# A change to a kernel

A Trainium2 kernel in raw Bass. Each change is traced through the code before it is run; then its result is given, and at the end why.

## The inputs

From the reference program:

~~~python
kernel_name = 'mk_gnn_ffn_d1_gnn_r16_f12fc8'
~~~

The reference program's inputs, by name, type and shape:

~~~text
x: float32 [6250, 256]
src: int32 [106250]
dst: int32 [106250]
edge_attr_4: float32 [106250, 4]
L0_gnn_mlp_w: float32 [5, 512, 256]
L0_gnn_mlp_b: float32 [5, 256]
L0_gnn_ew1: float32 [5, 1, 128]
L0_gnn_ew2: float32 [5, 3, 128]
L0_gnn_bn_g: float32 [5, 256]
L0_gnn_bn_b: float32 [5, 256]
L0_ffn_Wr: float32 [256, 8]
L0_ffn_W1s: float32 [256, 1024]
L0_ffn_b1s: float32 [1024]
L0_ffn_W2s: float32 [1024, 256]
L0_ffn_b2s: float32 [256]
L0_ffn_W1p: float32 [8, 256, 1024]
L0_ffn_b1p: float32 [8, 1024]
L0_ffn_W2p: float32 [8, 1024, 256]
L0_ffn_b2p: float32 [8, 256]
~~~

## The kernel

This version passes the check below. Parts that the changes do not touch are left out, as marked.

~~~python
from contextlib import ExitStack
import concourse.bass as bass
from concourse import mybir
F32 = mybir.dt.float32
BF16 = mybir.dt.bfloat16
I32 = mybir.dt.int32
ALU = mybir.AluOpType
ACT = mybir.ActivationFunctionType
AX_X = mybir.AxisListType.X
ds = bass.ds
P = 128
K = 4
# ... lines 13 to 19 left out
def build(nc, x, src, dst, attr, mlp_w, mlp_b, ew1, ew2, bn_g, bn_b,
# ... lines 21 to 46 left out
    UN = 7
    US = NT // UN
    ND = 3 * UN
    NG = NT - ND
    FIRST_D = 1
    QT = 6
    NQ = -(-ND // QT)
    CELLS = P * NT * P
    ROOM = CELLS + P
    LOOK = LAGS * WIN
    WIN_MAX = min(E - (P - 1) * WIN - LOOK, E - P * EWIN) // P
    ROUNDS = (6, 10, WIN)
    assert NT == UN * US and US == 7 and WIN_MAX > 0
    assert KD == 2 and (PAD_AT + R) * K <= COLS and MAXG < 256 and REST > 0 and L >= 3
    assert (NT - 1) % 4 == 0 and NT * X <= 512
    rows0 = nc.dram_tensor("rows0", (NP, W0 // 2), I32).ap()
    rows = nc.dram_tensor("rows", (NP, HW), BF16).ap()
    attr_rows = nc.dram_tensor("attr_rows", (P, COLS * A), F32).ap()
    dense = nc.dram_tensor("dense", (ND * ROOM, 1), BF16).ap()
    expert_in = nc.dram_tensor("expert_in", ((MAXB + 1) * TOK, D), F32).ap()
    expert_out = nc.dram_tensor("expert_out", (MAXB * TOK, D), F32).ap()
    with ExitStack() as ctx:
        def sb(name, shape, dt=F32):
            return ctx.enter_context(nc.sbuf_tensor(name, shape, dt))
        def sem(name):
            return ctx.enter_context(nc.semaphore(name))
        bank = ctx.enter_context(nc.psum_tensor("bank", [P, 8, 512], F32))
        feat_t = sb("feat_t", [P, KD, NP])
        resid = sb("resid", [P, NT, D])
        ident = sb("ident", [P, P])
        iota_row = sb("iota_row", [P, P])
        iota_bf = sb("iota_bf", [P, P], BF16)
        dinv = sb("dinv", [P, NT])
        dinv_n = sb("dinv_n", [P, NT])
        zero = sb("zero", [P, 512], BF16)
        ln_stats = sb("ln_stats", [P, NT, 6])
        ln_mv = sb("ln_mv", [P, NT, 2])
        ln_rstd = sb("ln_rstd", [P, NT])
        ln_std = sb("ln_std", [P, NT])
        ln_shift = sb("ln_shift", [P, NT])
        arena = sb("arena", [P, COLS * (2 + A) + 1024])
        src_col = arena[:, 0:COLS].bitcast(I32)
        dst_col = arena[:, COLS:2 * COLS]
        attr_col = arena[:, 2 * COLS:(2 + A) * COLS].rearrange("p (c a) -> p c a", a=A)
        SET = KD * F + KF * D
        sets = sb("sets", [P, 3 * SET + 1024])
        def dense_of(ap):
            return ap.rearrange("p (u c) -> p u c", c=US)[:, :, 1:6:2]
        def gathered_of(ap):
            return ap.rearrange("p (u c) -> p u c", c=US)[:, :, 0:7:2]
        def tile_runs(u):
            yield slice(u * US + 1, u * US + 6, 2), FIRST_D + u * 3, 3
            if u == 0:
                yield slice(0, 1), 0, 1
# ... lines 101 to 106 stand in the diff
                    if first_tile <= t < first_tile + n:
                        return slots.start + (t - first_tile) * (slots.step or 1)
        def x_runs(part):
            a, b = ((0, 4), (4, UN))[part]
            for u in range(a, b):
                for slots, first_tile, n in tile_runs(u):
                    if first_tile + n == NT:
                        slots, n = slice(slots.start, slots.stop - 2, 2), n - 1
                    yield (resid[:, slots, :], x[first_tile * P:(first_tile + n) * P, :].rearrange("(t p) d -> p t d", p=P))
            if part == 1:
                yield resid[0:LAST, NT - 1, :], x[(NT - 1) * P:N, :]
        scatter_at = sets[:, 3 * SET:3 * SET + ND * WIN].bitcast(I32).rearrange("p (i j) -> p i j", j=WIN)
        same = sets[:, 3 * SET + ND * WIN:3 * SET + 2 * ND * WIN].rearrange("p (i j) -> p i j", j=WIN)
        times = sets[:, 3 * SET + 2 * ND * WIN:3 * SET + 2 * ND * WIN + (ND * WIN + 1) // 2].bitcast(BF16)[:, 0:ND * WIN]\
            .rearrange("p (i j) -> p i j", j=WIN)
        high_parts = resid[:, :, :].rearrange("p t d -> p (t d)").bitcast(BF16).rearrange("p (t d) -> p t d", d=2 * D)
        def w1_set(s):
            return sets[:, s * SET:s * SET + KD * F].rearrange("p (k f) -> p k f", k=KD)
        def w2_set(s):
            return sets[:, s * SET + KD * F:(s + 1) * SET].rearrange("p (c d) -> p c d", c=KF)
        staged = [0]
        def stage(n):
            staged[0] += n
            assert staged[0] <= 3 * SET
            return sets[:, staged[0] - n:staged[0]]
        dst_int = stage(COLS).bitcast(I32).rearrange("p (b e) -> p b e", b=CB)
        src_int = stage(COLS).bitcast(I32).rearrange("p (b e) -> p b e", b=CB)
        dst_f = stage(COLS).rearrange("p (b e) -> p b e", b=CB)
        src_f = stage(COLS).rearrange("p (b e) -> p b e", b=CB)
        dst_ii = stage(COLS).bitcast(I32)
        lo_i = src_int.rearrange("p b e -> p (b e)")
        hi_i = dst_int.rearrange("p b e -> p (b e)")
        lo_b = stage(COLS // 2).bitcast(BF16)
        hi_b = stage(COLS // 2).bitcast(BF16)
        hi_half = stage(COLS)
        low_parts = sets[:, 0:NT * D // 2].bitcast(BF16).rearrange("p (t d) -> p t d", d=D)
        assert staged[0] >= NT * D // 2
        attr_in = stage(COLS * A).rearrange("p (b e a) -> p b e a", b=CB, a=A)
        c_lo = stage(CB)
        c_hi = stage(CB)
        tile_at = stage(NT)
        tile_at_end = stage(NT)
        chunk_up = stage(CB)
        chunk_down = stage(CB)
        act_lo = stage(NT * CB).rearrange("p (t b) -> p t b", t=NT)
        act_hi = stage(NT * CB).rearrange("p (t b) -> p t b", t=NT)
        bounds = stage(2 * NT)
        bounds_all = stage(2 * NT)
        first_c, last_c = (stage(NT) for _ in range(2))
        some = stage(NT)
        first_z = stage(NT)
        total = stage(4)
# ... lines 159 to 186 left out
        here = slice(WIN, 2 * WIN)
# ... lines 188 to 255 left out
        def edge_parts(flat, tile, w):
# ... lines 257 to 260 left out
            if w == 1:
                yield flat[0:a].rearrange("(k p e) -> p k e", p=P, e=P), tile[:, 0:full, :]
                yield flat[a:b].rearrange("(p e) -> p e", e=P), tile[0:r, full, :]
                yield flat[b:E].rearrange("(p e) -> p e", p=1), tile[r:r + 1, full, 0:REST]
            else:
                yield (flat[0:a, :].rearrange("(k p e) a -> p k (e a)", p=P, e=P),
                       tile[:, 0:full, :, :].rearrange("p k e a -> p k (e a)"))
                yield (flat[a:b, :].rearrange("(p e) a -> p (e a)", e=P),
                       tile[0:r, full, :, :].rearrange("p e a -> p (e a)"))
                yield (flat[b:E, :].rearrange("(p e) a -> p (e a)", p=1),
                       tile[r:r + 1, full, 0:REST, :].rearrange("p e a -> p (e a)"))
        def turns():
            for b in range(CB):
                yield "dst", b, 0
            for b in range(CB):
                yield "src", b, 0
            for a in range(A):
                for b in range(CB):
                    yield "attr", b, a
        TURNS = list(turns())
# ... lines 281 to 286 left out
        def place_edges(dve, i):
            what, b, a = TURNS[i]
            dve.wait_ge(turned, i + 1)
            col = slice(b * P, (b + 1) * P)
# ... lines 291 to 310 left out
        class Norm:
            def __init__(self, name, banks, rows):
                self.banks = banks
                self.rows = rows
                self.slots = len(banks)
# ... lines 316 to 323 left out
            def turn(self, pe, t, s):
                pe.wait_ge(self.ready, t + 1)
                pe.wait_ge(self.placed, t + 1)
                for k in range(KD):
                    mm = pe.transpose(bank[:, self.banks[s], k * P:(k + 1) * P],
                                      self.rows[:, s, k * P:(k + 1) * P], ident[:])
                mm.then_inc(self.turned, 1)
            def place(self, dve, t, s):
                dve.wait_ge(self.turned, t + (self.slots + 1))
# ... lines 333 to 335 left out
        def tile_pairs(engine, body, rest=0):
# ... lines 337 to 362 left out
        with nc.Block() as block:
            @block.sync
            def _(sp):
# ... lines 366 to 383 left out
                for part in range(2):
                    sp.wait_ge(x_in[part], 16 * len(list(x_runs(part))))
            @block.gpsimd
            def _(pool):
# ... lines 388 to 394 left out
                pool.iota(dense_of(neg_base[:]), [[-3 * P, UN], [-P, 3]], -FIRST_D * P, 0, **imp).then_inc(consts, 1)
                pool.iota(gathered_of(neg_base[:])[:, 1:UN, :], [[-4 * P, UN - 1], [-P, 4]], -(ND + 4) * P, 0, **imp)\
# ... lines 397 to 399 left out
                pool.iota(neg_d[:], [[-P, ND]], -FIRST_D * P, 0, **imp).then_inc(consts, 1)
# ... lines 401 to 414 left out
            def _(dve):
# ... lines 416 to 467 left out
                dve.wait_ge(x_in[0], 16 * len(list(x_runs(0))))
# ... lines 469 to 505 left out
                dve.wait_ge(x_in[1], 16 * len(list(x_runs(1))))
# ... lines 507 to 539 left out
                for u in range(UN):
                    for slots, first_tile, count_t in tile_runs(u):
                        last = dve.tensor_copy(dinv[:, slots], dinv_n[:, first_tile:first_tile + count_t])
# ... lines 543 to 575 left out
            def _(pe):
# ... lines 577 to 588 left out
                def count(t, s):
                    if not isinstance(t, int) or t < NT:
                        first_norm.turn(pe, t, s)
# ... lines 592 to 626 left out
        NPAIR = NT // 2 + 1
# ... lines 628 to 633 left out
        with nc.Block() as block:
            @block.sync
            def _(sp):
# ... lines 637 to 644 left out
                for u in range(UN):
                    sp.wait_ge(row0_lo, (u * US + US + 1) // 2)
                    for slots, first_tile, n in tile_runs(u):
                        to = rows0[first_tile * P:(first_tile + n) * P, :].rearrange("(t p) d -> p t d", p=P)
                        sp.dma_start(to[:, :, 1:1 + D], high_words[:, slots, :]).then_inc(row0_stored, 16)
                        sp.dma_start(to[:, :, 1 + D:W0 // 2], low_words[:, slots, :]).then_inc(row0_stored, 16)
# ... lines 651 to 657 left out
            def _(dve):
# ... lines 659 to 679 left out
                for p in range(NPAIR):
                    if p + 2 < NPAIR:
# ... lines 682 to 763 left out
            def _(act):
# ... lines 765 to 778 left out
                for p in range(NPAIR):
                    middle(p)
                    if p + 2 < NPAIR:
# ... lines 782 to 790 left out
            def _(pe):
                pe.wait_ge(w2_in, 48)
                for p in range(NPAIR):
# ... lines 794 to 824 left out
        NBLOCK = 3 * UN
# ... lines 826 to 847 left out
        NBATCH = 2 * UN
# ... lines 849 to 896 left out
        lane = work(1)
        edge_hot = hot_room[:, 0:EWIN * P].rearrange("p (j n) -> p j n", n=P)
        hi_hot = hot_room[:, EWIN * P:EWIN * (P + NT)].rearrange("p (j h) -> p j h", h=NT)
        def look_bank(i, h):
            return bank[:, (2, 6)[i % 2] + h, 0:HALF_W * NT]
        edge_w_set = sem("edge_w_set")
        edge_made = sem("edge_made")
        edge_v_set = sem("edge_v_set")
        edge_rows_set = sem("edge_rows_set")
        edge_turned = sem("edge_turned")
        edge_t_set = sem("edge_t_set")
        index_ready = sem("index_ready")
        gathered = [sem(f"gathered{r}") for r in range(R)]
        landed = sem("landed")
        hot_in = sem("hot_in")
        lanes_in = sem("lanes_in")
        attr_v = sem("attr_v")
        dense_in = [sem(f"dense_in{part}") for part in range(4)]
        dense_used = sem("dense_used")
        edge_steps = sem("edge_steps")
        take_v = sem("take_v")
        x_back = [sem(f"x_back{i}") for i in range(2)]
        pad_zero = sem("pad_zero")
        group_done = sem("group_done")
        rows_hi = sem("rows_hi")
        rows_mid = sem("rows_mid")
        rows_lo = sem("rows_lo")
        sum_done = sem("sum_done")
        sum_taken = sem("sum_taken")
        sum_turned = sem("sum_turned")
        sum_placed = sem("sum_placed")
        mixed = sem("mixed")
        mix_kept = sem("mix_kept")
        relu_done = sem("relu_done")
        attr_in_ring = sem("attr_in_ring")
        edge_win = sem("edge_win")
        edge_set = sem("edge_set")
        spread_in = sem("spread_in")
        spread_taken = sem("spread_taken")
        spread_far = sem("spread_far")
        spread_used = sem("spread_used")
        picked_v = sem("picked_v")
        edge_parts_in = sem("edge_parts_in")
        edge_summed = sem("edge_summed")
        stats_v = sem("stats_v")
        var_ready = sem("var_ready")
        std_ready = sem("std_ready")
        stats2_v = sem("stats2_v")
        coeffs = sem("coeffs")
        coeffs2 = sem("coeffs2")
        applied = sem("applied")
# ... lines 948 to 954 stand in the diff
            body(0, True, False)
            with engine.Fori(1, L - 1) as l:
                body(l, False, False)
            body(L - 1, False, True)
        def counter(engine, name):
            r = engine.alloc_register(name)
            engine.reg_mov(r, 0)
            return r
        MAX_ALL = L * NT * MAXG
        FILL = 8 * P
        WORD = 1 << 24
        slots_zero = sem("slots_zero")
        with nc.Block() as block:
            @block.sync
            def _(sp):
                quad = counter(sp, "sp_quad")
                steps_h = sp.value_load(plan_h[:, NG + ND:NG + ND + 1], min_val=1, max_val=NT * MAXG)
                def layer(l, first, final):
                    if not final:
                        if not first:
                            sp.wait_ge(edge_made, l)
                            gated(sp)
                        load_w2(sp, l + 1)
                    with placed(sp, mybir.EngineType.SP, 0, steps_h, 0):
                        now = sp.snap(quad, min_val=0, max_val=MAX_ALL)
                        for r in range(R):
                            sp.wait_ge(gathered[r], now * (16 * K) + 16 * K)
                            if not first:
                                gated(sp)
                                sp.wait_ge(hot_in, now * R + (r + 1))
                                gated(sp)
                            sp.sem_inc(landed, 1)
                        sp.reg_add(quad, quad, 1)
                    if final:
                        sp.wait_ge(sum_done, l * NT + (NT - 1))
                        sp.wait_ge(pad_zero, 1)
                        for part in range(2):
                            for to, rows_of in x_runs(part):
                                sp.dma_start(to, rows_of).then_inc(x_back[part], 16)
                        return
# ... lines 995 to 1004 stand in the diff
                sp.sem_inc(landed, R)
                for i in range(ND):
                    at = sp.value_load(starts_i[0:1, i:i + 1], min_val=0, max_val=WIN_MAX * P)
                    sp.dma_start(edge_attr[:, i, :, :].rearrange("p j a -> p (j a)"),
                                 attr[ds(at, P * EWIN), :].rearrange("(p j) a -> p (j a)", p=P)).then_inc(edge_win, 16)
                fill = [(expert_in, (MAXB + 1) * TOK), (expert_out, MAXB * TOK)]
                n = 0
                for rows_of, count in fill:
                    for a in range(0, count, FILL):
                        u = min(FILL, count - a) // P
                        sp.dma_start(rows_of[a:a + u * P, :].rearrange("(p u) d -> p u d", u=u),
                                     zero[:].bitcast(F32).unsqueeze(1).to_broadcast([P, u, D])).then_inc(slots_zero, 16)
                        n += 1
                        sp.wait_ge(slots_zero, 16 * n)
                in_layers(sp, layer)
            @block.gpsimd
            def _(pool):
                for j in range(ROUNDS[1], ROUNDS[2]):
                    scatter_round(pool, j)
                quad = counter(pool, "pool_quad")
                steps_h = pool.value_load(plan_h[:, NG + ND:NG + ND + 1], min_val=1, max_val=NT * MAXG)
                def layer(l, first, final):
                    if not first:
                        pool.wait_ge(rows_stored, l * (16 * ROW_STORES))
                        pool.wait_ge(edge_turned, -(-NBLOCK // 4))
                        gated(pool)
                    with placed(pool, mybir.EngineType.Pool, 0, steps_h, 0):
                        now = pool.snap(quad, min_val=0, max_val=MAX_ALL)
                        for r in range(R):
                            pool.wait_ge(index_ready, now * R + (r + 1))
                            gated(pool)
                            if not first:
                                pool.wait_ge(group_done, now * R + (r + 1))
                                gated(pool)
                            for j in range(r * K, r * K + K):
                                pool.indirect_dma_start(
                                    got0_words[:, j, 0:W0 // 2] if first else got[:, j, :], None, rows0 if first else rows,
                                    bass.IndirectOffsetOnAxis(ap=index[:, j:j + 1], axis=0)).then_inc(gathered[r], 16)
                        pool.reg_add(quad, quad, 1)
                    if final:
                        pool.wait_ge(sum_done, l * NT + (NT - 1))
                        pool.memset(resid[:, NT - 1, :], 0.0).then_inc(pad_zero, 1)
                        return
                    for p in range(NPAIR):
                        w = pair_width(p)
                        pool.wait_ge(row_taken, l * NPAIR + p + 5)
                        gated(pool)
                        pool.tensor_copy(high_parts[:, p * 2:p * 2 + w, D:2 * D], row_rest[:, p % 4, 0:w, :])\
                            .then_inc(rows_mid, 1)
                in_layers(pool, layer)
            @block.scalar
            def _(act):
# ... lines 1057 to 1073 left out
                def layer(l, first, final):
                    def relu(u, b):
                        off, n = BATCHES[b]
                        act.wait_ge(sum_placed, l * NT + u * US + (off + n + 1))
                        gated(act)
                        for k in range(KD):
                            span = feat_t[:, k, nodes(u * US + off, n)]
                            last = act.activation(span, span, ACT.Relu)
                        last.then_inc(relu_done, 1)
                    def keep(u, b):
# ... lines 1084 to 1086 left out
                        for k in range(KD):
                            last = act.activation(feat_t[:, k, nodes(u * US + off, n)], bank[:, MIX[k], 0:n * P], ACT.Identity,
                                                  bias=layer_b[:, ds(l, 1), k])
                        last.then_inc(mix_kept, 1)
                    def inner(step):
                        word = act.value_load(plan_h[:, ds(step, 1)], min_val=0, max_val=WORD - 1)
                        act.reg_alu(col, word, 255, ALU.bitwise_and)
                        act.reg_alu(col, col, K, ALU.mult)
                        act.reg_alu(n_r, word, 8, ALU.arith_shift_right)
                        act.reg_alu(n_r, n_r, 255, ALU.bitwise_and)
                        act.reg_alu(end, word, 16, ALU.arith_shift_right)
                        act.reg_alu(end, end, K, ALU.mult)
                        with act.Fori(0, act.snap(n_r, min_val=1, max_val=MAXG)):
                            indices(first)
                    def border():
                        act.reg_mov(col, end)
                        indices(first)
                    def load(u, j, part):
                        i = u * 3 + j
                        if part < 3:
                            wait_past(act, dense_used, (l * ND + i) * 3 + (part - 2))
                        else:
                            wait_past(act, sum_done, l * NT + u * US + 2 * j - 1 + (j > 0))
                        gated(act)
                        a, b = DENSE_PARTS[part:part + 2]
                        act.dma_start(dense_in_sb[:, a * P:b * P], dense_cells(i, a, b)).then_inc(dense_in[part], 16)
                    def unit(u, head):
                        if head:
                            for part in range(2, 4):
                                load(u, 0, part)
                        else:
                            load(u, 0, 0)
                        inner(u * 4)
                        if not head:
                            relu(u - 1, 0)
                            load(u, 0, 1)
                        border()
                        if not head:
                            load(u, 0, 2)
                        inner(u * 3 + NG)
                        if not head:
                            load(u, 0, 3)
                        inner(u * 4 + 1)
                        load(u, 1, 0)
                        border()
                        if not head:
                            relu(u - 1, 1)
                        keep(u, 0)
                        load(u, 1, 1)
                        inner(u * 3 + (NG + 1))
                        load(u, 1, 2)
                        inner(u * 4 + 2)
                        load(u, 1, 3)
                        border()
# ... lines 1141 to 1149 stand in the diff
                        for part in range(2):
                            wait_past(act, dense_used, l * ND * 3 + (part - 2))
                            gated(act)
                            a, b = DENSE_PARTS[part:part + 2]
                            act.dma_start(dense_in_sb[:, a * P:b * P], dense_cells(0, a, b)).then_inc(dense_in[part], 16)
                    if first:
                        first_loads(0)
                    unit(0, True)
                    with placed(act, mybir.EngineType.Activation, 1, UN, 0) as u:
                        unit(u, False)
                    relu(UN - 1, 0)
                    relu(UN - 1, 1)
                    if not final:
                        first_loads(l + 1)
                    act.wait_ge(var_ready, l + 1)
                    act.activation(bn_std[:], bn_var[:], ACT.Sqrt).then_inc(std_ready, 1)
                    act.wait_ge(coeffs, l + 1)
                    def apply(i):
                        nt = min(BT, NT - i * BT)
                        for k in range(KD):
                            span = feat_t[:, k, i * BT * P:(i * BT + nt) * P]
                            last = act.activation(span, span, ACT.Identity if final else ACT.Relu,
                                                  bias=bn_shift[:, k:k + 1], scale=bn_scale[:, k:k + 1])
                        last.then_inc(applied, 1)
                    def high(p):
                        w = pair_width(p)
                        act.wait_ge(row_turned, l * NPAIR + p + 1)
                        gated(act)
                        for u in range(w):
                            t = p * 2 + u
                            last = act.activation(high_parts[:, t, 0:D], bank[:, ROW_BANKS[p % 4], u * D:(u + 1) * D], ACT.Copy,
                                                  scale=dinv[:, t:t + 1])
                        last.then_inc(rows_hi, 1)
                    if final:
                        for i in range(NB):
                            apply(i)
                        return
                    apply(0)
                    apply(1)
                    for p in range(NPAIR):
                        high(p)
                        if p % 2 == 0 and p // 2 + 2 < NB:
                            apply(p // 2 + 2)
                    if first:
                        for i in range(-(-NBLOCK // 4)):
                            a, b = i * 4 * P, min(NBLOCK, i * 4 + 4) * P
                            act.wait_ge(edge_turned, i + 1)
                            act.activation(edge_t[:, a:b], bank[:, EDGE_BANKS[i % 4], 0:b - a], ACT.Copy).then_inc(edge_t_set, 1)
                for i in range(ND):
                    at = act.value_load(starts_i[0:1, i:i + 1], min_val=0, max_val=WIN_MAX * P)
                    for flat, into in ((dst, edge_dst), (src, edge_src)):
                        act.dma_start(into[:, i, :], flat[ds(at, P * EWIN)].rearrange("(p j) -> p j", p=P))\
# ... lines 1202 to 1219 left out
            def _(dve):
# ... lines 1221 to 1228 left out
                def layer(l, first, final):
                    def place(u, c):
                        q = l * NT + u * US + c
# ... lines 1232 to 1237 left out
                        here = feat_t[:, :, nodes(u * US + c)]
                        dve.tensor_tensor(here, bank[:, 2, 0:D].rearrange("p (k n) -> p k n", k=KD), here, ALU.add)\
                            .then_inc(sum_placed, 1)
                    def stats(u, b, n):
                        m = u * 2 + b
                        dve.wait_ge(relu_done, l * NBATCH + m + 1)
                        for k in range(KD):
                            last = dve.bn_stats(bn_rec[:, k, ds(m, 1), :].rearrange("p a s -> p (a s)"),
                                                feat_t[:, k, ds((u * US + BATCHES[b][0]) * P, n)])
# ... lines 1247 to 1296 left out
                    def take(u, c, b):
                        slot = u * US + c
# ... lines 1299 to 1350 left out
                    def unit(u, head):
                        if not head:
                            take(u - 1, 5, 5)
                        inner(u * 4, neg_base[:, ds(u * US, 1)])
                        if not head:
# ... lines 1356 to 1360 left out
                        if not head:
# ... lines 1362 to 1365 left out
                        inner(u * 4 + 1, neg_base[:, ds(u * US + 2, 1)])
# ... lines 1367 to 1370 left out
                        if not head:
# ... lines 1372 to 1374 left out
                        inner(u * 4 + 2, neg_base[:, ds(u * US + 4, 1)])
# ... lines 1376 to 1381 left out
                        inner(u * 4 + 3, neg_base[:, ds(u * US + 6, 1)])
                        place(u, 4)
                        border(u * 4 + 3)
                    if not first:
                        dve.wait_ge(w2_in, (l + 1) * 48)
                        gated(dve)
                        for k in range(KD):
                            of = slice(A - 1, A) if k == 0 else slice(0, A - 1)
# ... lines 1390 to 1394 left out
                    with placed(dve, mybir.EngineType.DVE, 1, UN, 0) as u:
                        unit(u, False)
                    take(UN - 1, 5, 5)
                    place(UN - 1, 5)
                    take(UN - 1, 6, 1)
                    place(UN - 1, 6)
                    stats(UN - 1, 0, 4 * P)
# ... lines 1402 to 1406 left out
                    link(stats(UN - 1, 1, 2 * P + LAST))
# ... lines 1408 to 1419 left out
                    def turned_pair(p, w):
                        dve.wait_ge(row_turned, l * NPAIR + p + 1)
                        gated(dve)
                        return bank[:, ROW_BANKS[p % 4], 0:w * D].rearrange("p (t d) -> p t d", t=w)
                    def rest(p):
                        w = pair_width(p)
                        dve.wait_ge(rows_lo, l * NPAIR + p + 1)
                        gated(dve)
                        dve.wait_ge(rows_hi, l * NPAIR + p + 1)
# ... lines 1429 to 1435 left out
                    def low(p):
                        w = pair_width(p)
                        dve.wait_ge(rows_mid, l * NPAIR + p + 1)
                        gated(dve)
                        dve.tensor_tensor(low_parts[:, p * 2:p * 2 + w, :], row_rest[:, p % 4, 0:w, :],
                                          high_parts[:, p * 2:p * 2 + w, D:2 * D], ALU.subtract).then_inc(rows_lo, 1)
                    def add_final(p):
                        w = pair_width(p)
                        for part in range(2):
                            if p * 2 + w > HALF or part == 0:
                                dve.wait_ge(x_back[part], 16 * len(list(x_runs(part))))
                        here = resid[:, p * 2:p * 2 + w, :]
                        dve.tensor_tensor(here, turned_pair(p, w), here, ALU.add).then_inc(row_taken, 1)
                    def final_stats(p):
                        dve.wait_ge(row_taken, l * NPAIR + p + 5)
                        for t in range(p * 2, min(p * 2 + 2, NT)):
                            dve.bn_stats(ln_stats[:, t, :], resid[:, t, :]).then_inc(stats2_v, 1)
                    if final:
                        add_final(0)
                        for p in range(NPAIR):
                            if p + 1 < NPAIR:
# ... lines 1457 to 1461 left out
                    for p in range(NPAIR):
                        if p + 2 < NPAIR:
                            rest(p + 2)
                        low(p)
                    if first:
# ... lines 1467 to 1479 left out
                        for n, part in enumerate((*part_b, left[1])):
                            for m in range(PARTS):
                                a = m * AP3 + n * A
                                to = bass.AP(edge_rows.tensor, edge_rows.offset + a,
                                             [edge_rows.ap[0], [3 * EDGE_ROWS, UN], [EDGE_ROWS // 3, US], [1, A]])
                                last = dve.tensor_copy(to, part.rearrange("p (u c a) -> p u c a", c=US, a=A))
# ... lines 1486 to 1510 left out
                def pick(i):
# ... lines 1512 to 1514 left out
                    for h in range(2):
                        part = slice(h * HALF_W, (h + 1) * HALF_W)
# ... lines 1517 to 1535 left out
                dve.tensor_copy(edge_sum[:, :, :].rearrange("p (u c) a -> p u c a", c=US)[:, :, 1:6:2, :],
# ... lines 1537 to 1540 left out
                dve.sem_inc(rows_lo, 4)
# ... lines 1542 to 1544 left out
            def _(pe):
# ... lines 1546 to 1557 left out
                def layer(l, first, final):
# ... lines 1559 to 1619 left out
                        pe.reg_alu(n_r, word, 8, ALU.arith_shift_right)
                        pe.reg_alu(n_r, n_r, 255, ALU.bitwise_and)
                        with pe.Fori(0, pe.snap(n_r, min_val=1, max_val=MAXG)):
                            group(b)
                    def light_or_heavy(step, b):
                        word = pe.value_load(plan_h[:, ds(step, 1)], min_val=0, max_val=WORD - 1)
                        pe.reg_alu(n_r, word, 8, ALU.arith_shift_right)
                        pe.reg_alu(n_r, n_r, 255, ALU.bitwise_and)
                        pe.reg_alu(to_r, word, 16, ALU.arith_shift_right)
                        pe.reg_alu(to_r, to_r, 5 - b, ALU.mult)
                        pe.reg_add(to_r, to_r, b)
                        with pe.Fori(0, pe.snap(n_r, min_val=1, max_val=MAXG)):
                            group(pe.snap(to_r, min_val=0, max_val=5))
                    def dense_sums(u, j, part, more=()):
                        pe.wait_ge(dense_in[part], l * (16 * ND) + u * 48 + (j * 16 + 16))
                        gated(pe)
                        for t in range(DENSE_PARTS[part], DENSE_PARTS[part + 1]):
                            if t - DENSE_PARTS[part] in more:
                                more[t - DENSE_PARTS[part]]()
                            s = slot_of_tile(t)
                            cells = dense_in_sb[:, t * P:(t + 1) * P]
                            if first:
                                if t == 0:
                                    zeroed(5)
                                pe.matmul(bank[:, 5, 0:D], cells, high_parts[:, s, 0:D], start=False, stop=False)
                                pe.matmul(bank[:, 5, 0:D], cells, high_parts[:, s, D:2 * D], start=False, stop=False)
                                mm = pe.matmul(bank[:, 5, 0:D], cells, low_parts[:, s, :], start=False, stop=t == NT - 1)
                            else:
                                pe.matmul(bank[:, 5, 0:2 * D], cells, high_parts[:, s, :], start=t == 0, stop=False)
                                mm = pe.matmul(bank[:, 5, D:2 * D], cells, low_parts[:, s, :], start=False, stop=False)
                        if part < 3:
                            mm.then_inc(dense_used, 1)
                            return
                        if not first:
                            mm = edges_of(u, 2 * j + 1, 5)
                        mm.then_inc(sum_done, 1)
                    def turn(u, c):
                        q = l * NT + u * US + c
                        pe.wait_ge(sum_taken, q + 3)
                        gated(pe)
                        for k in range(KD):
                            mm = pe.transpose(bank[:, 2, k * P:(k + 1) * P], summed[:, k * P:(k + 1) * P], ident[:])
                        mm.then_inc(sum_turned, 1)
                    def mix(u, b, f):
                        off, n = BATCHES[b]
                        if f == 0:
                            pe.wait_ge(mix_kept, l * NBATCH + u * 2 + (b + 1))
                            gated(pe)
                        for k in range(KD):
                            mm = pe.matmul(bank[:, MIX[f], 0:n * P], mix_w[:, k, f * P:(f + 1) * P],
                                           feat_t[:, k, nodes(u * US + off, n)], start=k == 0, stop=k == KD - 1)
                        if f == KD - 1:
                            mm.then_inc(mixed, 1)
# ... lines 1673 to 1700 stand in the diff
                    pe.wait_ge(row_taken, l * NPAIR + 4)
                    gated(pe)
                    if not first:
                        pe.wait_ge(edge_w_set, l)
                        gated(pe)
                        for k in range(KD):
                            mm = pe.matmul(bank[:, 4, 0:D], edge_w[:, k, :], mix_w[:, KD + k, :], start=k == 0, stop=k == KD - 1)
                        mm.then_inc(edge_made, 1)
                        pe.wait_ge(edge_t_set, -(-NBLOCK // 4))
                    zeroed(0)
                    unit(0, True)
                    with placed(pe, mybir.EngineType.PE, 1, UN, 0) as u:
                        unit(u, False)
                    if first:
                        pe.reg_add(turns_h, turns_h, R)
                    turn(UN - 1, 5)
                    pe.matmul(bank[:, 0, 0:WB], zero[:, 0:P], zero[:, 0:WB], start=False, stop=True)
                    turn(UN - 1, 6)
                    if not final:
                        pe.wait_ge(w2_in, (l + 2) * 48)
                    for i in range(NB):
                        pe.wait_ge(applied, l * NB + i + 1)
                        for t in range(i * BT, min(i * BT + BT, NT), 2):
                            pe.wait_ge(row_taken, l * NPAIR + t // 2 + 1)
                            for u in range(min(2, NT - t)):
                                for k in range(KD):
                                    at = feat_t[:, k, (t + u) * P:(t + u + 1) * P]
                                    to = bank[:, ROW_BANKS[t // 2 % 4], u * D:(u + 1) * D]
                                    if final:
                                        mm = pe.transpose(to[:, k * P:(k + 1) * P], at, ident[:])
                                    else:
                                        mm = pe.matmul(to, at, mix_w[:, KD + k, :], start=k == 0, stop=k == KD - 1)
                            mm.then_inc(row_turned, 1)
                    if first:
                        pe.wait_ge(edge_rows_set, 1)
                        for i in range(NBLOCK):
                            if i % 4 == 0 and i >= 16:
                                pe.wait_ge(edge_t_set, i // 4 - 3)
                            mm = pe.transpose(bank[:, EDGE_BANKS[i // 4 % 4], i % 4 * P:(i % 4 + 1) * P],
                                              edge_rows[:, i * EDGE_ROWS:i * EDGE_ROWS + P], ident[:])
                            if i % 4 == 3 or i == NBLOCK - 1:
                                mm.then_inc(edge_turned, 1)
                def spread_out(n):
                    if n >= 2:
                        pe.wait_ge(spread_taken, n - 1)
                    for u in range(LG):
                        mm = pe.matmul(bank[:, n % 2, u * P:(u + 1) * P],
                                       edge_lo[:, n * LG + u:n * LG + u + 1].to_broadcast([P, P]), ident_b,
                                       start=True, stop=True)
                    mm.then_inc(spread_in, 1)
                def look_up(n):
# ... lines 1752 to 1810 left out
        with nc.Block() as block:
# ... lines 1812 to 1823 left out
            def _(dve):
# ... lines 1825 to 1835 left out
                dve.sem_inc(second_norm.placed, second_norm.slots)
# ... lines 1837 to 1860 left out
            def _(pe):
# ... lines 1862 to 1865 left out
                pe.sem_inc(second_norm.turned, second_norm.slots)
                LAG = 2
                def logits(i):
                    nt = min(4, NT - i * 4)
                    pe.wait_ge(second_norm.placed, i * 4 + nt + second_norm.slots)
# ... lines 1871 to 1882 left out
                for t in range(NT):
                    second_norm.turn(pe, t, t % 4)
# ... lines 1885 to 1910 left out
        before = room(P // 2).bitcast(BF16)
# ... lines 1912 to 2138 left out
        def experts(engine, name, body, before=None, after=None):
# ... lines 2140 to 2153 left out
        with nc.Block() as block:
            @block.sync
            def _(sp):
                def load(at):
                    sp.wait_ge(rows_turned, at + 1)
                    gated(sp)
                    sp.dma_start(block_in, block_rows_of(expert_in, at)).then_inc(rows_in, 16)
                def body(e, s, at):
                    load(at + 1)
# ... lines 2163 to 2168 left out
                load(0)
# ... lines 2170 to 2209 left out
            def _(pe):
                def turn(at):
                    pe.wait_ge(rows_in, at * 16 + 16)
                    pe.wait_ge(rows_placed, at + 1)
                    for k in range(KD):
                        for u in range(TB):
                            mm = pe.transpose(bank[:, 6, (k * TB + u) * P:(k * TB + u + 1) * P],
                                              block_in[:, u, k * P:(k + 1) * P], ident[:])
                    mm.then_inc(rows_turned, 1)
# ... lines 2219 to 2221 left out
                def body(e, s, at):
                    pe.wait_ge(rows_placed, at + 2)
                    slot = turned_rows[:, ds(at % 2, 1), :, :].rearrange("p a k n -> p (a k) n")
                    routed.tensor(pe, at, s, lambda k: slot[:, k, :], TB, between=lambda: turn(at + 1))
                pe.sem_inc(routed.down_done, KF)
                pe.sem_inc(rows_turned, 1)
                turn(0)
# ... lines 2229 to 2314 left out
~~~

## The check

Each version is built for the chip and then run in the instruction-level simulator with its race detector on. The run must end, and the outputs must be finite and agree with the reference within bounds. A version can fail by a data race, a semaphore race, a deadlock, NaN or inf, wrong values, a read of memory that it has not written, or a refusal by the build. The simulator fills memory that was never written with NaN and refuses most reads of bytes that still belong to an earlier tile.

## Change 1, to the kernel above

~~~diff
--- before.py
+++ after.py
@@ -101,6 +101,12 @@
                 yield slice(2, 7, 2), FIRST_D + ND, 3
             else:
                 yield slice(u * US, u * US + 7, 2), ND + u * 4, 4
+        def store_steps():
+            for u in range(UN - 1):
+                yield u * US + US, list(tile_runs(u))
+            a, t, g = (UN - 1) * US, FIRST_D + (UN - 1) * 3, ND + (UN - 1) * 4
+            yield a + 4, [(slice(a + 1, a + 4, 2), t, 2), (slice(a, a + 4, 2), g, 2)]
+            yield a + 7, [(slice(a + 5, a + 6), t + 2, 1), (slice(a + 4, a + 7, 2), g + 2, 2)]
         def slot_of_tile(t):
             for u in range(UN):
                 for slots, first_tile, n in tile_runs(u):
@@ -948,7 +954,7 @@
         row_turned = sem("row_turned")
         row_taken = sem("row_taken")
         rows_stored = sem("rows_stored")
-        ROW_STORES = sum(2 * len(list(tile_runs(u))) for u in range(UN))
+        ROW_STORES = sum(2 * len(runs) for _, runs in store_steps())
         def placed(engine, kind, a, b, slot):
             return nc.Fori(a, b, engines=bass.OrderedEngineSet([engine.engine]), head_slot={kind: slot})
         def in_layers(engine, body):
@@ -995,10 +1001,10 @@
                     sp.wait_ge(mixed, (l + 1) * NBATCH)
                     gated(sp)
                     load_w1(sp, l + 1)
-                    for u in range(UN):
-                        sp.wait_ge(rows_lo, l * NPAIR + (u * US + US + 1) // 2 + 4)
+                    for slots_done, runs in store_steps():
+                        sp.wait_ge(rows_lo, l * NPAIR + (slots_done + 1) // 2 + 4)
                         gated(sp)
-                        for slots, first_tile, n in tile_runs(u):
+                        for slots, first_tile, n in runs:
                             to = rows[first_tile * P:(first_tile + n) * P, :].rearrange("(t p) d -> p t d", p=P)
                             sp.dma_start(to[:, :, 0:2 * D], high_parts[:, slots, :]).then_inc(rows_stored, 16)
                             sp.dma_start(to[:, :, 2 * D:HW], low_parts[:, slots, :]).then_inc(rows_stored, 16)
@@ -1141,9 +1147,9 @@
                         load(u, 2, 0)
                         inner(u * 3 + (NG + 2))
                         load(u, 2, 1)
+                        load(u, 2, 2)
                         inner(u * 4 + 3)
                         keep(u, 1)
-                        load(u, 2, 2)
                         load(u, 2, 3)
                         border()
                     def first_loads(l):
@@ -1673,28 +1679,28 @@
                     def unit(u, head):
                         dense_sums(u, 0, 0, () if head else {0: lambda: turn(u - 1, 5)})
                         inner(u * 4, 0)
-                        dense_sums(u, 0, 1, () if head else {0: lambda: turn(u - 1, 6)})
+                        dense_sums(u, 0, 1, () if head else {5: lambda: turn(u - 1, 6)})
                         if head and not first:
                             pe.wait_ge(edge_v_set, l)
                             gated(pe)
                         border(u, 0, 0, 1)
                         dense_sums(u, 0, 2, {1: lambda: mix(u, 0, 0), 5: lambda: mix(u, 0, 1)})
                         light_or_heavy(u * 3 + NG, 1)
-                        dense_sums(u, 0, 3, {0: lambda: turn(u, 0)})
+                        dense_sums(u, 0, 3, {5: lambda: turn(u, 0)})
                         inner(u * 4 + 1, 1)
                         dense_sums(u, 1, 0, {0: lambda: turn(u, 1)})
                         border(u, 2, 1, 0)
                         dense_sums(u, 1, 1)
                         light_or_heavy(u * 3 + (NG + 1), 0)
-                        dense_sums(u, 1, 2, {0: lambda: turn(u, 2)})
+                        dense_sums(u, 1, 2, {5: lambda: turn(u, 2)})
                         inner(u * 4 + 2, 0)
                         dense_sums(u, 1, 3)
                         border(u, 4, 0, 1)
                         dense_sums(u, 2, 0, {0: lambda: turn(u, 3), 8: lambda: mix(u, 1, 0), 11: lambda: mix(u, 1, 1)})
                         light_or_heavy(u * 3 + (NG + 2), 1)
-                        dense_sums(u, 2, 1, {0: lambda: turn(u, 4)})
+                        dense_sums(u, 2, 1, {5: lambda: turn(u, 4)})
+                        dense_sums(u, 2, 2)
                         inner(u * 4 + 3, 1)
-                        dense_sums(u, 2, 2)
                         dense_sums(u, 2, 3)
                         border(u, 6, 1, 0)
                     pe.wait_ge(w1_in, (l + 1) * 16)
~~~

### Trace

1. The diff, hunk by hunk.
   - `store_steps()` is new: per-unit steps for u = 0..5, then unit 6 split into two steps. It touches slot slices and DRAM row ranges.
   - `ROW_STORES` is now counted from `store_steps()`; the gpsimd wait on `rows_stored` uses it.
   - The sync layer loop iterates `store_steps()`, waits on `rows_lo`, and stores `high_parts` and `low_parts` to `rows`.
   - scalar `unit`: `load(u, 2, 2)` moves ahead of `inner(u * 4 + 3)` and `keep(u, 1)`.
   - tensor `unit`: several `turn` calls move from key 0 to key 5 (parts 1, 3, 2, 1), and `dense_sums(u, 2, 2)` moves ahead of `inner(u * 4 + 3, 1)`.

2. Store geometry. UN = 7, US = 7, NT = 49, ND = 21, FIRST_D = 1.
   - `tile_runs(6)` gives slots 43, 45, 47 for tiles 19, 20, 21, and slots 42, 44, 46, 48 for tiles ND + 24 = 45 to 48.
   - In the split, a = 42, t = 1 + 18 = 19, g = 21 + 24 = 45.
   - First step: slice(43, 46, 2) is slots 43, 45 for tiles 19, 20; slice(42, 46, 2) is slots 42, 44 for tiles 45, 46.
   - Second step: slice(47, 48) is slot 47 for tile 21; slice(46, 49, 2) is slots 46, 48 for tiles 47, 48.
   - Each slot maps to the same tile as before, with counts 2, 2, 1, 2. Shapes match n.

3. Store waits. NPAIR = 49 // 2 + 1 = 25.
   - For u = 0 the yield is 7, and (7 + 1) // 2 + 4 = 8, the old value (0 + 7 + 1) // 2 + 4.
   - For the first step of unit 6, a + 4 = 46: 47 // 2 = 23 pairs, covering slots 0..45. The slots read are 42 to 45, so pair 22 (slots 44, 45) is the last needed.
   - For the second step, 49: 50 // 2 = 25 pairs, covering slots 0..48, as before.
   - Does the +4 hold? `dve.sem_inc(rows_lo, 4)` gives the offset, and `low(p)` adds one per pair. `low(p)` waits `rows_mid`, and it reads the `high_parts` D:2D half. The 0:D half comes from `rows_hi`, which `rest(p)` waits for before the later `low(p)`. The order is the one older steps rely on, and 23 pairs finish before the read.

4. Store count. The old sum has runs of 3 for u = 0 and 2 for u = 1..6, so 15 runs and 30 stores. The new sum is 3 + 5 × 2 + 2 + 2 = 17 runs, 34 stores. The Pool wait is `l * (16 * ROW_STORES)`, and the sync loop issues exactly 34 per non-final layer. Both use the same generator, so l × 544 is the full total. The row0 stores of an earlier block still use `tile_runs` and their own `row0_stored`; the printed lines show no link to `ROW_STORES`. At l = 4, the last layer, 2176 is a modest count. Other waits on `rows_stored` are not printed.

5. Does an added DMA raise a semaphore out of order? The Pool waits only for a full multiple of one layer's total, and layer l's stores follow Pool's use of the earlier total. The Trainium skill warns that shared semaphores only mean landed data at the full sum; here the wait is the full sum.

6. Scalar `load(u, 2, 2)`. For i = 3u + 2, part 2, it waits `dense_used` past (l × 21 + i) × 3 + 0, so all parts of the preceding dense tile i − 1 up to its part 2 are used: three increments per tile. The wait sits on ACT, now before `inner(u * 4 + 3)` and `keep(u, 1)`. Tile i − 1 is j = 1, whose part 2 runs on PE in `dense_sums(u, 1, 2)`. Could ACT block there while PE awaits an ACT act that comes later?
   - PE before that point needs: `dense_in` of (u,1,2), loaded earlier by ACT; the gathers for `inner(u * 4 + 1)`, border 2 and `light_or_heavy(NG + 1)`, whose indices ACT made earlier; and `turn(u, 2)`, moved to key 5 of that part.
   - `mix(u, 0, …)` sits in `dense_sums(u, 0, 2)` and needs `mix_kept` for u * 2 + 1, from `keep(u, 0)`.

7. Look at that key. `mix(u, 0, 0)` waits `mix_kept >= l * NBATCH + 2u + 1`, while `keep(u, 0)` comes in ACT's unit after `load(u, 1, 0)`, which waits `dense_used` past the count for tile i − 1's part 0. So does `mix(u, 0)` at PE part (0,2) wait for a later `keep`? The body of `keep` has its waits left out; it copies bank MIX into feat_t after `mixed`. `mix` writes `MIX[f]` from feat_t of batch b, and `keep(u, 0)` evacuates it, so `mix_kept` for 2u + 1 appears to rest on a preset increment, which is not printed. These lines are unchanged, and `keep(u, 0)` then concerns the preceding use of the bank.

8. PE order of `mix(u, 1, …)`: in `dense_sums(u, 2, 0)`, keys 8 and 11. `keep(u, 1)` follows `mixed` for it. ACT now does `load(u, 2, 2)` first, which needs only (u,1,2); then `inner(u * 4 + 3)`, then `keep(u, 1)`. PE's mix at (u,2,0) needs an earlier `mix_kept` from `keep(u, 0)`, earlier in ACT's list. No cycle appears.

9. PE `dense_sums(u, 2, 2)` now precedes `inner(u * 4 + 3, 1)`. It needs `dense_in[2]` at l·16·21 + 48u + 48, supplied by the moved `load(u, 2, 2)`. ACT reaches it after `inner(u * 3 + (NG + 2))` and `load(u, 2, 1)`. The latter waits (l·21 + i)·3 − 1, so (u,1,1). ACT's `indices` may need landed gathers, whose waits are left out; PE consumes those groups for `light_or_heavy(NG + 2)` before part (2,1), still earlier. Nothing here waits on `inner(u * 4 + 3)`.

10. Does moving the part mix accumulators? `dense_sums` accumulates in bank 5. `inner(u * 4 + 3, 1)` uses group index 1, with `light_or_heavy` mapping to 0, 1 or 5. The index is the bank, as `pe.snap(to_r, min_val=0, max_val=5)` shows. `inner(…, 1)` writes bank 1 and the dense sums write bank 5. Swapping independent banks leaves both sums intact. The preceding `light_or_heavy(u * 3 + (NG + 2), 1)` targets 1 or 5: with 5 − b = 4 it gives 1 + 4 = 5. It still stands between parts 0 and 1, after the `start` at t == 0.

11. Moved turns. Keys must lie in the part's range: `t - DENSE_PARTS[part] in more`. A key 5 needs at least 6 tiles in parts 1, 2 and 3. `DENSE_PARTS` is not printed, but key 5 is already used in part 2 and keys 8, 11 in part 0; four parts over 49 tiles are about 12 each. For an uneven split, parts 1 and 3 rest on an unseen line.

12. `turn(u, c)` reads `summed` and writes bank 2, then raises `sum_turned`. Is the order of turns kept? The sequence is turn(u−1,5) at (0,0), (u−1,6) at (0,1), (u,0) at (0,3), (u,1) at (1,0), and so on, unchanged. For turn(u,0) at (0,3) key 5, `dense_sums(u, 0, 3)` then ends with `sum_done`. DVE must put `place(u, 0)` where it does not block what PE needs before key 5. ACT's `load(u, 0, 3)` waits `sum_done` past l·49 + 7u − 1, which PE gives earlier. DVE's indicator work is separate, and only 5 tiles of matmuls stand between; they need only `dense_in[3]`, already awaited at the part's head.

13. Does an interleaved transpose break the accumulation? Bank 2 differs from bank 5, and the Trainium skill puts the clearing of written-bits per bank and quadrant. Bank 2's `look_bank` use belongs to the pre-layer work, outside `unit`.

14. turn(u−1,6) at (0,1) key 5: ACT's `relu(u - 1, 1)` needs it through `sum_placed`, after `load(u, 1, 0)`, which needs (u,0,0). `load(u, 0, 2)` and `load(u, 0, 3)` stand before that relu. PE completes (0,1) without them. `relu(u - 1, 0)` waits for off + n + 1, at most slots up to 4, placed earlier.

15. Forecast. No step ends in a fault. The riskiest new access is the early store of slots 42 to 45, closed by the 23-pair `rows_lo` wait; the next is ACT's earlier `load(u, 2, 2)`, closed by its `dense_used` wait on (u,1,2). The unseen `DENSE_PARTS` and `keep` waits leave some doubt. A pass is expected.

Verdict before the run: it passes the check (chance of passing: 81 in 100).

### Result

The version passed the check. It also gave the right result on a Trainium2 chip.

## Why change 1 passed

A near version failed with a data race:

~~~text
PsumBankConflict: PSUM bank conflict (core 0): PE WRITE(bank) and the earlier DVE READ(bank) both use PSUM bank 5, partitions 0-31, and nothing orders them: the earlier instruction is DVE instruction #907 and engine PE is only synchronized with DVE instructions through #903.
[cut]
~~~

From that version to this one:

~~~diff
--- before.py
+++ after.py
@@ -955,5 +955,5 @@
         row_taken = sem("row_taken")
         rows_stored = sem("rows_stored")
-        ROW_STORES = sum(2 * len(list(tile_runs(u))) for u in range(UN))
+        ROW_STORES = sum(2 * len(runs) for _, runs in store_steps())
         def placed(engine, kind, a, b, slot):
             return nc.Fori(a, b, engines=bass.OrderedEngineSet([engine.engine]), head_slot={kind: slot})
@@ -1678,5 +1678,5 @@
                             mm.then_inc(mixed, 1)
                     def unit(u, head):
-                        dense_sums(u, 0, 0, () if head else {5: lambda: turn(u - 1, 5)})
+                        dense_sums(u, 0, 0, () if head else {0: lambda: turn(u - 1, 5)})
                         inner(u * 4, 0)
                         dense_sums(u, 0, 1, () if head else {5: lambda: turn(u - 1, 6)})
@@ -1689,5 +1689,5 @@
                         dense_sums(u, 0, 3, {5: lambda: turn(u, 0)})
                         inner(u * 4 + 1, 1)
-                        dense_sums(u, 1, 0, {5: lambda: turn(u, 1)})
+                        dense_sums(u, 1, 0, {0: lambda: turn(u, 1)})
                         border(u, 2, 1, 0)
                         dense_sums(u, 1, 1)
@@ -1697,5 +1697,5 @@
                         dense_sums(u, 1, 3)
                         border(u, 4, 0, 1)
-                        dense_sums(u, 2, 0, {5: lambda: turn(u, 3), 8: lambda: mix(u, 1, 0), 11: lambda: mix(u, 1, 1)})
+                        dense_sums(u, 2, 0, {0: lambda: turn(u, 3), 8: lambda: mix(u, 1, 0), 11: lambda: mix(u, 1, 1)})
                         light_or_heavy(u * 3 + (NG + 2), 1)
                         dense_sums(u, 2, 1, {5: lambda: turn(u, 4)})
~~~

The place most likely to break is the delayed turns. `turn` also carries PE's `pe.wait_ge(sum_taken, q + 3)`, so moving it moves that wait past bank writes. Bank 5 is refilled by each part 0: `dense_sums` writes `bank[:, 5, ...]` from t == 0, while DVE's `take(UN - 1, 5, 5)` drains slot 5 from bank 5. The three part-0 turns, `turn(u - 1, 5)`, `turn(u, 1)` and `turn(u, 3)`, stay at key 0, so the wait precedes the first write.

The near version put those three at key 5, letting five tiles write bank 5 first. Its message, a PE write against an earlier DVE read of bank 5, with PE synchronized only through #903 and not #907, fits that; the message does not name the source lines, so the exact pair is likely one of these.

The turns moved to key 5 here sit in parts 1, 2 and 3, where bank 5 is already being filled. By the printed arguments they concern slots 6, 0, 2 and 4 in banks 1 and 0, and each still precedes the `border` that passes to that bank; the bodies of `border` and `take` are left out.

The rule, that two engines may not touch one bank and quadrant unordered, comes from the message and the PSUM page. `ROW_STORES` also matches the 34 stores; its failure alone is not run.

The trace in hindsight. One sentence is false: step 6 says that the `mix_kept` count which `mix(u, 0, ...)` waits for comes from `keep(u, 0)`, but `keep(u, 0)` empties the bank that this `mix` fills, so it must come later. Step 7 sees this, though its last words should speak of the wait, not of `keep(u, 0)`, as concerning the bank's preceding use. The forecast rested on steps 3, 4, 6 and 9, which otherwise hold on recount: 23 and 25 pairs, 17 runs, 34 stores, 544 per layer, and the moved load's target 3i.

The deciding point was missed: steps 11 to 13 treat the moved turns by range, order and accumulation, and do not ask which bank the `sum_taken` wait inside `turn` protects. Step 15 names the store and the load as riskiest, not this.

Steps 7 and 8 guess a preset of `mix_kept`; step 11 guesses `DENSE_PARTS`; step 13 guesses when `look_bank` is used; step 14's "slots up to 4" rests on unprinted `BATCHES`. The pass settles that no deadlock was met in the run.

To carry over. When a helper that contains a semaphore wait is moved later among PSUM writes, check which bank's drain that wait covers and whether any write to that bank now comes before it.
